# A change to a kernel

A Trainium2 kernel in raw Bass. Each change is traced through the code before it is run; then its result is given, and at the end why.

## The inputs

From the reference program:

~~~python
kernel_name = 'mk_gnn_resnorm_d2_gnn_r8_73d3f7'
~~~

The reference program's inputs, by name, type and shape:

~~~text
x: float32 [6250, 128]
src: int32 [106250]
dst: int32 [106250]
edge_type_40: int32 [106250]
edge_weight: float32 [106250]
L0_gnn_rFeatures: float32 [40, 128]
L0_gnn_relation_weights: float32 [40, 128, 128]
L0_gnn_loop_weight: float32 [128, 128]
L1_gnn_W1: float32 [128, 128]
L1_gnn_W2: float32 [128, 128]
L1_gnn_b1: float32 [1, 128]
L1_gnn_b2: float32 [1, 128]
~~~

## The kernel

This version passes the check below. Parts that the changes do not touch are left out, as marked.

~~~python
from contextlib import ExitStack
import concourse.bass as bass
from concourse import mybir
ALU = mybir.AluOpType
ACT = mybir.ActivationFunctionType
AX_X = mybir.AxisListType.X
F32 = mybir.dt.float32
F32R = mybir.dt.float32r
BF16 = mybir.dt.bfloat16
I32 = mybir.dt.int32
P = 128
TILE_EDGES = P
GROUP_TILES = 4
GROUP_EDGES = GROUP_TILES * TILE_EDGES
ITER_GROUPS = 4
SLOTS = ITER_GROUPS * GROUP_TILES
WINDOW = 64
TILE_WINDOW = 12
ITER_WINDOW = 136
LAGS = (6, 5)
# ... lines 21 to 26 stand in the diff
NO_TYPE = 1 << 10
NO_NODE = 1 << 20
# ... lines 29 to 31 left out
BANK = 512
def at_least(eng, sem, count):
    if not isinstance(count, int) or count > 0:
        eng.wait_ge(sem, count)
def build(nc, x, src, dst, edge_type, edge_weight, r_features, r_weights, loop_weight,
          w1, w2, b1, b2, out):
    N, D = x.shape
    E = src.shape[0]
    R = r_weights.shape[0]
    assert D == P
    NODE_TILES = -(-N // P)
    LAST_ROWS = N - (NODE_TILES - 1) * P
    NP = NODE_TILES * P
    GROUPS = -(-E // (ITER_GROUPS * GROUP_EDGES)) * ITER_GROUPS
    ITERS = GROUPS // ITER_GROUPS
    GROUP_BLOCKS = -(-GROUPS // P)
# ... lines 48 to 61 stand in the diff
    SPANS = 5
    with ExitStack() as ctx:
        def sb(name, shape, dt=F32):
            return ctx.enter_context(nc.sbuf_tensor(name, shape, dt))
        def sem(name):
# ... lines 67 to 74 stand in the diff
        joint_iota = sb("joint_iota", [P, JOINT])
        relation_w = sb("relation_w", [P, R * D])
        r_feat = sb("r_feat", [R, D])
# ... lines 78 to 84 left out
        E_SHAPE = [P, GROUPS, GROUP_TILES]
        e_joint = sb("e_joint", E_SHAPE)
        e_src = sb("e_src", E_SHAPE)
        e_type = sb("e_type", E_SHAPE)
# ... lines 89 to 98 left out
        sums = sb("sums", [P, 2, S_COLS])
        scratch = sums[:, :, :].rearrange("p s c -> p (s c)")
# ... lines 101 to 117 left out
        gathered_parts = sb("gathered_parts", [P, SLOTS, 2, D], F32R)
        gathered = sb("gathered", [P, SLOTS, D])
        x_in = [gathered[:, b * SPLIT_TILES:(b + 1) * SPLIT_TILES, :] for b in range(2)]
        x_parts = [gathered_parts[:, b * SPLIT_TILES:(b + 1) * SPLIT_TILES, :, :] for b in range(2)]
# ... lines 122 to 130 stand in the diff
        counts = counts_rows[0:R, :]
        node_x = sb("node_x", [P, D])
        count_tile = sb("count_tile", [R, P])
# ... lines 134 to 145 left out
        residual = sb("residual", [P, D])
# ... lines 147 to 158 stand in the diff
        base_in = sem("base_in")
        pad_set = sem("pad_set")
        consts_set = sem("consts_set")
# ... lines 162 to 176 left out
        tile_sums_ready = sem("tile_sums_ready")
        tile_added = sem("tile_added")
# ... lines 179 to 183 left out
        counts_ready = sem("counts_ready")
        counts_added = sem("counts_added")
# ... lines 186 to 189 left out
        products_ready = sem("products_ready")
# ... lines 191 to 200 stand in the diff
        gen_onehot_ready = sem("gen_onehot_ready")
        gen_sum_ready = sem("gen_sum_ready")
        gen_added = sem("gen_added")
        acc_cleared = sem("acc_cleared")
# ... lines 205 to 207 left out
        agg_ready = sem("agg_ready")
# ... lines 209 to 230 left out
        def group_no(layer, i, q):
# ... lines 232 to 237 stand in the diff
        prep_in = [f_joint, f_src, f_type, f_local, f_dst, raw_weight]
        prep_out = [e_joint, e_src, e_type, e_local, e_dst, e_weight]
# ... lines 240 to 246 left out
        def tile_count(i, k):
            return i * SLOTS + k + 1
        def run_fast(eng, lag, iteration, node_tile, finish, tile_first=False):
# ... lines 250 to 264 left out
        def run_fast_pairs(eng, lag, iteration, node_tile, finish):
            def pair(p, with_tiles):
                for s in range(2):
                    i = 2 * p + s
                    has_last = with_tiles and not (isinstance(i, int) and i == lag)
                    iteration(i, s, i - lag if with_tiles else None, i - lag - 1 if has_last else None)
            pair(0, False)
            with eng.Fori(1, lag // 2) as p:
                pair(p, False)
            pair(lag // 2, True)
            with eng.Fori(lag // 2 + 1, ITERS // 2) as p:
                pair(p, True)
            finish()
            for j in range(ITERS - lag, NODE_TILES):
                node_tile(j)
        def run_general(eng, iteration, node_tile):
            iteration(0)
            with eng.Fori(1, ITERS) as i:
                iteration(i)
            node_tile(0)
            with eng.Fori(1, NODE_TILES) as j:
                node_tile(j)
        block = ctx.enter_context(nc.Block())
        @block.sync
        def _(sp):
# ... lines 290 to 356 left out
            for layer in range(2):
                if layer == 1:
                    sp.wait_ge(x1_stored, 16 * NODE_TILES)
# ... lines 360 to 363 left out
            sp.wait_ge(out_stored, 16 * NODE_TILES)
        @block.gpsimd
        def _(pool):
# ... lines 367 to 369 left out
            nc.gpsimd.memset(raw_weight[1], 0.0).then_inc(pad_set, 1)
# ... lines 371 to 377 stand in the diff
                           allow_small_or_imprecise_dtypes=True).then_inc(consts_set, 1)
            nc.gpsimd.iota(joint_iota[:, :], pattern=[[1, JOINT]], base=0, channel_multiplier=0,
                           allow_small_or_imprecise_dtypes=True).then_inc(consts_set, 1)
# ... lines 381 to 398 stand in the diff
                        ).then_inc(gather_done[k], 16)
            for layer in range(2):
                if layer == 0:
# ... lines 402 to 407 stand in the diff
        @block.scalar
        def _(act):
# ... lines 410 to 414 left out
            def split_high(step):
                at_least(act, parts_stored[step % 2], 16 * (step // 2))
                act.wait_ge(x_loaded[step % 2], 16 * split_dmas(step))
                nc.scalar.copy(x_parts[step % 2][:, :, 0, :], x_in[step % 2][:, :, :]).then_inc(x_high_ready, 1)
# ... lines 419 to 429 left out
                    store_prep(n)
# ... lines 431 to 456 stand in the diff
                        at_least(act, joint_ready_act, n - 1)
                        key = e_joint[:, :, :].rearrange("p g q -> p (g q)")[:, bass.ds(i * SLOTS + k, 1)]
                        nc.scalar.activation(distance[:, :], joint_iota[:, :], ACT.Abs, bias=key,
                                             scale=-1.0).then_inc(distance_ready, 1)
                        act.wait_ge(distance_ready, n)
# ... lines 462 to 480 stand in the diff
                act.wait_ge(degree_ready, j + 1)
# ... lines 482 to 486 left out
                                     scale=degree_norm).then_inc(activated_ready, 1)
# ... lines 488 to 495 stand in the diff
            def node_tile1(j):
                act.wait_ge(proj_ready, tile_no(1, j))
                at_least(act, leaky_ready, j)
                nc.scalar.mul(squares[:, :], node_proj, SLOPE).then_inc(sloped_ready, 1)
# ... lines 500 to 502 left out
                act.wait_ge(squares_ready, j + 1)
# ... lines 504 to 512 stand in the diff
        @block.vector
        def _(dve):
            steps = [0]
            def step(ins):
                steps[0] += 1
                ins.then_inc(dve_prep, 1)
# ... lines 519 to 531 left out
            def edge_floats():
                dve.wait_ge(edges_in, 16 * 4 * (GROUP_BLOCKS + 1))
                for b in range(GROUP_BLOCKS):
                    nc.vector.tensor_copy(f_dst[b], raw_dst[b])
                    nc.vector.tensor_copy(f_src[b], raw_src[b])
                    ins = nc.vector.tensor_copy(f_type[b], raw_type[b])
                step(ins)
            def local_destinations():
                for b in range(GROUP_BLOCKS):
                    nc.vector.tensor_scalar(f_local[b], f_dst[b], f_dst[b][:, 0:1], None, ALU.subtract)
                    for q in range(GROUP_TILES):
                        tile = slice(q * P, (q + 1) * P)
                        ins = nc.vector.tensor_scalar(f_tile_local[b][:, tile], f_dst[b][:, tile],
                                                      f_dst[b][:, q * P:q * P + 1], None, ALU.subtract)
                step(ins)
                for b in range(GROUP_BLOCKS):
                    ins = nc.vector.scalar_tensor_tensor(f_joint[b], f_type[b], float(TILE_WINDOW), f_tile_local[b],
                                                         ALU.mult, ALU.add)
# ... lines 550 to 556 stand in the diff
                    nc.vector.tensor_reduce(span[:, b, 0:1], f_local[b], AX_X, ALU.min)
                    nc.vector.tensor_reduce(span[:, b, 3:4], f_tile_local[b], AX_X, ALU.min)
                    ins = nc.vector.tensor_tensor(span[:, b, 2:3], group_floor[:, b:b + 1], f_dst[b][:, 0:1],
                                                  ALU.subtract)
                step(ins)
                for b in range(GROUP_BLOCKS):
                    ins = nc.vector.tensor_reduce(span[:, b, 1:2], f_inside[b], AX_X, ALU.max)
                step(ins)
                for b in range(GROUP_BLOCKS):
                    ins = nc.vector.scalar_tensor_tensor(f_inside[b], f_tile_local[b], float(NO_NODE // 2),
# ... lines 567 to 615 left out
            step(nc.vector.tensor_tensor(over_sum[:, 2:3], over_sum[:, 1:2], offset_over[:, 1:2], ALU.add))
            nc.vector.tensor_scalar(general[:, :], over_sum[:, 2:3], 0.5, None, ALU.is_gt).then_inc(general_set, 1)
            dve.wait_ge(weights_in, 16 * 6)
# ... lines 619 to 631 stand in the diff
                    hot, window_iota[:, None, :].to_broadcast([P, GROUP_TILES, WINDOW]),
                    local[:, :, None].to_broadcast([P, GROUP_TILES, WINDOW]), ALU.is_equal)
            def make_weighted_onehot(i, q):
# ... lines 635 to 637 left out
                make_dst_onehot(g, hot).then_inc(onehot_eq, 1)
                weight = e_weight[:, bass.ds(g, 1), :].rearrange("p a q -> p (a q)")
                dve.wait_ge(onehot_eq, g + 1)
                nc.vector.tensor_tensor(hot, hot, weight[:, :, None].to_broadcast([P, GROUP_TILES, WINDOW]),
                                        ALU.mult).then_inc(onehot_ready, 1)
            def load_base(g):
# ... lines 644 to 657 stand in the diff
                dve.wait_ge(sums_ready, g + 1)
                at_least(dve, sums_added, g)
                near = acc[:, bass.ds(base, WINDOW)]
                nc.vector.tensor_tensor(near, near, psum[:, q, 0:WINDOW], ALU.add).then_inc(sums_added, 1)
            def iteration(i):
                for q in range(ITER_GROUPS):
                    make_weighted_onehot(i, q)
                    if not isinstance(i, int) or i > 0:
                        add_sums(i - 1, q)
# ... lines 667 to 671 left out
            def add_tile(i, s, k, offset):
                n = tile_count(i, k)
                dve.wait_ge(tile_sums_ready, n)
# ... lines 675 to 682 stand in the diff
                dve.wait_ge(iter_products_part, CLEAR_PARTS * (i + 1))
                at_least(dve, iter_added, i)
                near = acc[:, bass.ds(base, ITER_WINDOW)]
                nc.vector.tensor_tensor(near, near, psum[:, SUM_BANK, 0:ITER_WINDOW],
                                        ALU.add).then_inc(iter_added, 1)
# ... lines 688 to 695 stand in the diff
                        nc.vector.tensor_scalar(joint_onehot[:, k % ADD_LAG, :], joint_iota[:, :], key, None,
                                                ALU.is_equal).then_inc(joint_ready_dve, 1)
                    if k == 0 and not first:
# ... lines 699 to 715 stand in the diff
                    if k >= ADD_LAG:
                        add_tile(i, s, k - ADD_LAG, offsets[k - ADD_LAG])
                    elif not first:
# ... lines 719 to 729 stand in the diff
                last_j = last - LAGS[0]
                for k in range(ADD_LAG):
                    add_tile(last, 1, k + SLOTS - ADD_LAG, offsets[k])
# ... lines 733 to 740 stand in the diff
            def make_messages(g, q):
                for k in range(GROUP_TILES):
# ... lines 743 to 745 left out
                    nc.vector.tensor_tensor(residual[:, :], gathered_parts[:, slot, 0, :].bitcast(F32),
                                            gathered_parts[:, slot, 1, :].bitcast(F32),
                                            ALU.add).then_inc(parts_summed, 1)
# ... lines 749 to 751 left out
                    for r in range(R):
# ... lines 753 to 764 left out
                        else:
                            dve.wait_ge(message_step, n * R + r)
                            ins = nc.vector.scalar_tensor_tensor(message, product, mask, message,
                                                                 ALU.mult, ALU.add)
                        ins.then_inc(message_step, 1)
                dve.wait_ge(message_step, (g + 1) * GROUP_TILES * R)
# ... lines 771 to 774 left out
            def general_iteration(layer, i):
                this_iteration[0] = i
                for q in range(ITER_GROUPS):
                    g = i * ITER_GROUPS + q
                    if layer == 0:
# ... lines 780 to 788 stand in the diff
                        if isinstance(w, int) and w == 0:
                            nc.vector.tensor_copy(rel_dst[:, :], where).then_inc(gen_rel, 1)
                        else:
                            nc.vector.tensor_scalar(rel_dst[:, :], rel_dst[:, :], -float(WINDOW), None,
                                                    ALU.add).then_inc(gen_rel, 1)
                        dve.wait_ge(gen_rel, n + 1)
# ... lines 795 to 801 stand in the diff
                            hot, window_iota[:, None, :].to_broadcast([P, GROUP_TILES, WINDOW]),
                            rel_dst[:, :, None].to_broadcast([P, GROUP_TILES, WINDOW]), ALU.is_equal
                        ).then_inc(gen_eq, 1)
                        dve.wait_ge(gen_eq, n + 1)
                        if layer == 0:
                            nc.vector.tensor_scalar(rel_dst[:, :], rel_dst[:, :], 0.0, None,
                                                    ALU.add).then_inc(gen_onehot_ready, 1)
                        else:
                            weight = e_weight[:, bass.ds(g, 1), :].rearrange("p a q -> p (a q)")
                            nc.vector.tensor_tensor(hot, hot,
                                                    weight[:, :, None].to_broadcast([P, GROUP_TILES, WINDOW]),
                                                    ALU.mult).then_inc(gen_onehot_ready, 1)
# ... lines 814 to 820 stand in the diff
                        dve.nop(nofuse=True)
# ... lines 822 to 825 left out
                    dve.wait_ge(counts_ready if layer == 0 else sums_ready, group_no(0, i, q))
                    dve.nop(nofuse=True)
                    added = counts_added if layer == 0 else sums_added
                    nc.vector.tensor_copy(rel_dst[:, :], where_of(g)).then_inc(added, 1)
                    dve.wait_ge(added, group_no(0, i, q))
            def where_of(g):
                return e_dst[:, bass.ds(g, 1), :].rearrange("p a q -> p (a q)")
            def norm_stats(layer, j):
# ... lines 834 to 836 left out
            def norm_mean_var(layer, j):
# ... lines 838 to 840 left out
            def norm_eps(layer, j):
                dve.wait_ge(mean_var_ready, tile_no(layer, j))
                nc.vector.tensor_scalar(var_eps, mean_var[:, 1:2], LN_EPS, None, ALU.add).then_inc(var_eps_ready, 1)
            def norm_reciprocal(layer, j):
                dve.wait_ge(std_ready, tile_no(layer, j))
                nc.vector.reciprocal(rstd, std).then_inc(rstd_ready, 1)
            def norm_result(layer, j):
                dve.wait_ge(rstd_ready, tile_no(layer, j))
# ... lines 849 to 855 stand in the diff
            def take_bias(j):
                cols = acc[:, bass.ds(j * P, P)]
                dve.wait_ge(bias_ready, j + 1)
# ... lines 859 to 867 stand in the diff
            def add_residual(j):
                dve.wait_ge(activated_ready, j + 1)
                dve.wait_ge(node_loaded, 16 * (j + 1))
                nc.vector.tensor_tensor(residual[:, :], activated[:, :], node_x[:, :],
                                        ALU.add).then_inc(residual_ready, 1)
            def node_tile0(j):
                take_bias(j)
                degree_reciprocal(j)
                add_residual(j)
                layer_norm(0, j)
            def node_tile1(j):
                n = tile_no(1, j)
                cols = acc[:, bass.ds(j * P, P)]
# ... lines 881 to 893 left out
                nc.vector.scalar_tensor_tensor(residual[:, :], activated[:, :], inv_length, node_x[:, :],
                                               ALU.mult, ALU.add).then_inc(residual_ready, 1)
                layer_norm(1, j)
            def finish1():
                for q in range(ITER_GROUPS):
                    add_sums(ITERS - 1, q)
                dve.wait_ge(sums_added, GROUPS)
# ... lines 901 to 912 stand in the diff
                for q in range(GROUP_TILES):
                    ins = nc.tensor.transpose(psum[:, n % 8, q * P:(q + 1) * P],
                                              prep_in[a][b][:, q * P:(q + 1) * P], identity[:, :])
                ins.then_inc(prep_transposed, 1)
# ... lines 917 to 924 left out
            def group_sums(k0, hot, slots_ready):
                bank = k0 // GROUP_TILES % RING
                for k in range(GROUP_TILES):
                    slots_ready(k0 + k)
# ... lines 929 to 940 stand in the diff
                    at_least(pe, sums_added, group_no(0, i, q) - ITER_GROUPS)
                    group_sums(q * GROUP_TILES, onehot[:, q, :, :],
                               lambda k: pe.wait_ge(gather_done[k], 16 * (ITERS + i + 1))).then_inc(sums_ready, 1)
            def relations(i, s, r0, r1):
                for r in range(r0, r1):
                    ins = nc.tensor.matmul(psum[:, SUM_BANK, 0:ITER_WINDOW], relation_w[:, r * D:(r + 1) * D],
                                           sums[:, s, r * ITER_WINDOW:(r + 1) * ITER_WINDOW],
                                           start=(r == 0), stop=(r == R - 1))
                    if (r + 1) % (R // CLEAR_PARTS) == 0:
                        ins.then_inc(iter_products_part, 1)
            def iteration0(i, s, j, last_j):
                first = isinstance(i, int) and i == 0
# ... lines 953 to 955 left out
                for k in range(SLOTS):
# ... lines 957 to 962 left out
                        pe.wait_ge(joint_ready_act, i * len(ACT_ONEHOTS) + ACT_ONEHOTS.index(k) + 1)
# ... lines 964 to 979 stand in the diff
                            at_least(pe, iter_added, i - 1)
                        relations(i - 1, 1 - s, relation, relation + RELATIONS_BEHIND[k])
                        relation += RELATIONS_BEHIND[k]
            def finish0():
                pe.wait_ge(tile_added, TILES)
                pe.wait_ge(iter_added, ITERS - 1)
# ... lines 986 to 998 left out
            def general_iteration(layer, i):
                if isinstance(i, int) and layer == 0:
                    pe.wait_ge(relation_w_in, 16)
                for q in range(ITER_GROUPS):
                    g = i * ITER_GROUPS + q
                    for k in range(q * GROUP_TILES, (q + 1) * GROUP_TILES):
                        pe.wait_ge(gather_done[k], 16 * (layer * ITERS + i + 1))
                    if layer == 0:
                        messages(i, q)
                    def window(w):
# ... lines 1009 to 1011 left out
                        for k in range(GROUP_TILES):
                            ins = nc.tensor.matmul(psum[:, 0, 0:WINDOW], gathered[:, q * GROUP_TILES + k, :],
# ... lines 1014 to 1020 stand in the diff
                        window(w)
# ... lines 1022 to 1030 stand in the diff
                nc.tensor.matmul(node_bias, r_feat[:, :], count_tile[:, :], start=True, stop=True)
                nc.tensor.matmul(node_degree, count_tile[:, :], ones[0:R, 0:1],
                                 start=True, stop=True).then_inc(bias_ready, 1)
            def loop_product(j):
                pe.wait_ge(agg_ready, j + 1)
# ... lines 1036 to 1038 left out
            def node_tile0(j):
                bias_products(j)
                loop_product(j)
# ... lines 1042 to 1076 left out
~~~

## The check

Each version is built for the chip and then run in the instruction-level simulator with its race detector on. The run must end, and the outputs must be finite and agree with the reference within bounds. A version can fail by a data race, a semaphore race, a deadlock, NaN or inf, wrong values, a read of memory that it has not written, or a refusal by the build. The simulator fills memory that was never written with NaN and refuses most reads of bytes that still belong to an earlier tile.

## Change 1, to the kernel above

~~~diff
--- before.py
+++ after.py
@@ -21,6 +21,7 @@
 ADD_LAG = 8
 ACT_ONEHOTS = (1, 3, 5, 7, 9, 11, 13, 15)
 RELATIONS_BEHIND = {2: 3, 3: 3, 4: 4, 5: 3, 6: 3, 7: 4, 8: 3, 9: 3, 10: 4, 11: 3, 12: 3, 13: 4}
+ROW_PARTS = (4, 2)
 CLEAR_PARTS = 4
 CLEARS = {0: 0, 2: 1, 4: 2, 6: 3}
 SPLIT_TILES = 7
@@ -48,14 +49,15 @@
     ACC_COLS = NP + ITER_WINDOW
     TILES = ITERS * SLOTS
     JOINT = R * TILE_WINDOW
-    S_COLS = R * ITER_WINDOW
+    BLOCKS = R + 1
+    S_COLS = BLOCKS * ITER_WINDOW
     DVE_ONEHOTS = tuple(k for k in range(SLOTS) if k not in ACT_ONEHOTS)
     WINDOWS = -(-N // WINDOW)
     CHUNKS = R * D // BANK
     CHUNK_RELATIONS = BANK // D
     SPLIT_STEPS = NODE_TILES // SPLIT_TILES
     assert 2 * SPLIT_TILES <= SLOTS
-    assert JOINT <= BANK and sum(RELATIONS_BEHIND.values()) == R and R % CLEAR_PARTS == 0
+    assert BLOCKS * TILE_WINDOW <= BANK and sum(RELATIONS_BEHIND.values()) == R and R % CLEAR_PARTS == 0
     assert GROUPS == -(-E // GROUP_EDGES) and GROUP_BLOCKS == 2 and NODE_TILES % SPLIT_TILES == 0
     x_split = nc.dram_tensor("x_split", [N, 2 * D], F32, kind="Internal").ap()
     x1_rows = nc.dram_tensor("layer0_result", [N, D], F32, kind="Internal").ap()
@@ -67,8 +69,7 @@
             return ctx.enter_context(nc.semaphore(name))
         identity = sb("identity", [P, P])
         ones = sb("ones", [P, P])
-        zeros = sb("zeros", [P, P])
-        zeros_wide = sb("zeros_wide", [P, S_COLS // 20])
+        zeros_wide = sb("zeros_wide", [P, ITER_WINDOW])
         window_iota = sb("window_iota", [P, WINDOW])
         type_iota = sb("type_iota", [P, R])
         group_floor = sb("group_floor", [P, GROUP_BLOCKS])
@@ -122,9 +123,13 @@
         joint_onehot = sb("joint_onehot", [P, ADD_LAG, JOINT], F32R)
         distance = sb("distance", [P, JOINT])
         gather_rows = sb("gather_rows", [P, SLOTS], I32)
-        onehot = sb("onehot", [P, ITER_GROUPS, GROUP_TILES, WINDOW])
-        dst_onehot = sb("dst_onehot", [P, ITER_GROUPS, GROUP_TILES, WINDOW], BF16)
-        type_onehot = sb("type_onehot", [P, ITER_GROUPS, GROUP_TILES, R], BF16)
+        ONEHOTS = SLOTS * WINDOW
+        onehot = scratch[:, 0:ONEHOTS].rearrange("p (g q w) -> p g q w", g=ITER_GROUPS, q=GROUP_TILES)
+        type_onehot = sb("type_onehot", [P, SLOTS, P], BF16)
+        tile_local = sb("tile_local", [P, SLOTS])
+        tile_dst_onehot = sb("tile_dst_onehot", [P, SLOTS, TILE_WINDOW], BF16)
+        dst_onehot = scratch[:, ONEHOTS:ONEHOTS + GROUP_TILES * WINDOW // 2].bitcast(BF16).rearrange(
+            "p (q w) -> p q w", q=GROUP_TILES)
         rel_dst = sb("rel_dst", [P, GROUP_TILES])
         acc = sb("acc", [P, ACC_COLS])
         counts_rows = sb("counts", [P, ACC_COLS])
@@ -147,12 +152,11 @@
         result = sb("result", [P, D])
         psum = ctx.enter_context(nc.psum_tensor("psum", [P, 8, BANK], F32))
         RING = 4
-        SUM_BANK, NODE_BANK, COUNT_BANKS = 4, 6, (5, 7)
+        SUM_BANK, NODE_BANK, COUNT_BANK = 4, 6, 5
         node_bias = psum[:, NODE_BANK, 0:P]
         node_degree = psum[:, NODE_BANK, P:P + 1]
         node_proj = psum[:, NODE_BANK, 2 * P:3 * P]
-        def count_sums(q):
-            return psum[0:R, COUNT_BANKS[q % 2], 0:WINDOW]
+        count_sums = psum[0:R, COUNT_BANK, 0:WINDOW]
         weights_in = sem("weights_in")
         relation_w_in = sem("relation_w_in")
         edges_in = sem("edges_in")
@@ -191,10 +195,11 @@
         rows_ready = sem("rows_ready")
         gather_done = [sem(f"gather_done{k}") for k in range(SLOTS)]
         onehot_eq = sem("onehot_eq")
-        type_onehot_ready = sem("type_onehot_ready")
+        tile_local_ready = sem("tile_local_ready")
+        count_onehots_ready = sem("count_onehots_ready")
+        iter_counts_added = sem("iter_counts_added")
         onehot_ready = sem("onehot_ready")
         sums_ready = sem("sums_ready")
-        acc_added = sem("acc_added")
         sums_added = sem("sums_added")
         gen_rel = sem("gen_rel")
         gen_eq = sem("gen_eq")
@@ -232,6 +237,11 @@
             return layer * GROUPS + i * ITER_GROUPS + q + 1
         def tile_no(layer, j):
             return layer * NODE_TILES + j + 1
+        def row_parts(layer, i, h):
+            return layer * ROW_PARTS[0] * ITERS + ROW_PARTS[layer] * i + h + 1
+        def part_slots(layer, h):
+            size = SLOTS // ROW_PARTS[layer]
+            return range(h * size, (h + 1) * size)
         def split_dmas(step):
             return step // 2 + 1 + (step == SPLIT_STEPS - 1)
         PREP = [(a, b) for a in range(6) for b in range(GROUP_BLOCKS)]
@@ -371,7 +381,6 @@
             nc.gpsimd.memset(tile_base[:, :, :], 0).then_inc(pad_set, 1)
             nc.gpsimd.memset(ones[:, :], 1.0).then_inc(consts_set, 1)
             nc.gpsimd.memset(identity[:, :], 0.0).then_inc(consts_set, 1)
-            nc.gpsimd.memset(zeros[:, :], 0.0).then_inc(consts_set, 1)
             nc.gpsimd.iota(window_iota[:, :], pattern=[[1, WINDOW]], base=0, channel_multiplier=0,
                            allow_small_or_imprecise_dtypes=True).then_inc(consts_set, 1)
             nc.gpsimd.iota(type_iota[:, :], pattern=[[1, R]], base=0, channel_multiplier=0,
@@ -381,18 +390,19 @@
             nc.gpsimd.iota(group_floor[:, :], pattern=[[P // ITER_GROUPS * P, GROUP_BLOCKS]],
                            base=-P * (LAGS[1] - 1), channel_multiplier=P // ITER_GROUPS,
                            allow_small_or_imprecise_dtypes=True).then_inc(consts_set, 1)
-            pool.wait_ge(consts_set, 7)
+            pool.wait_ge(consts_set, 6)
             nc.gpsimd.affine_select(out=identity[:, :], in_=identity[:, :], compare_op=ALU.not_equal, fill=1.0,
                                     base=0, pattern=[[-1, P]], channel_multiplier=1).then_inc(consts_set, 1)
             nc.gpsimd.memset(acc[:, :], 0.0).then_inc(acc_cleared, 1)
             nc.gpsimd.memset(counts_rows[:, :], 0.0).then_inc(acc_cleared, 1)
+            nc.gpsimd.memset(type_onehot[:, :, :], 0.0).then_inc(acc_cleared, 1)
             def iteration(layer, i):
                 rows, slots = (x_split, gathered_parts[:, :, :, :].rearrange("p s a d -> p s (a d)").bitcast(F32)
                                ) if layer == 0 else (x1_rows, gathered[:, :, :])
-                for h in range(2):
-                    pool.wait_ge(rows_ready, 2 * (layer * ITERS + i) + h + 1)
+                for h in range(ROW_PARTS[layer]):
+                    pool.wait_ge(rows_ready, row_parts(layer, i, h))
                     pool.nop(nofuse=True)
-                    for k in range(h * SLOTS // 2, (h + 1) * SLOTS // 2):
+                    for k in part_slots(layer, h):
                         nc.gpsimd.indirect_dma_start(
                             slots[:, k, :], None, rows,
                             bass.IndirectOffsetOnAxis(ap=gather_rows[:, k:k + 1], axis=0),
@@ -402,6 +412,10 @@
                     for step in (SPLIT_STEPS - 2, SPLIT_STEPS - 1):
                         pool.wait_ge(parts_stored[step % 2], 16 * split_dmas(step))
                 else:
+                    pool.wait_ge(agg_ready, NODE_TILES - 3)
+                    nc.gpsimd.memset(acc[:, 0:(NODE_TILES - 3) * P], 0.0).then_inc(acc_cleared, 1)
+                    pool.wait_ge(agg_ready, NODE_TILES)
+                    nc.gpsimd.memset(acc[:, (NODE_TILES - 3) * P:ACC_COLS], 0.0).then_inc(acc_cleared, 1)
                     pool.wait_ge(x1_stored, 16 * NODE_TILES)
                 with pool.Fori(0, ITERS) as i:
                     iteration(layer, i)
@@ -431,26 +445,34 @@
             act.wait_ge(prep_stored_dve, len(PREP) // 2)
             act.wait_ge(zeros_wide_set, 1)
             def write_rows(layer, i, h):
+                slots = part_slots(layer, h)
+                groups = len(slots) // GROUP_TILES
                 if layer == 0:
-                    at_least(act, tile_sums_ready, tile_count(i, (h + 1) * SLOTS // 2 - 1) - SLOTS)
+                    at_least(act, tile_sums_ready, tile_count(i, slots[-1]) - SLOTS)
                 else:
                     at_least(act, tile_sums_ready, TILES)
-                    at_least(act, sums_ready, group_no(0, i, 2 * h + 1) - ITER_GROUPS)
-                nc.scalar.copy(gather_rows[:, h * SLOTS // 2:(h + 1) * SLOTS // 2].rearrange(
-                    "p (g q) -> p g q", q=GROUP_TILES),
-                    e_src[:, bass.ds(i * ITER_GROUPS + 2 * h, 2), :]).then_inc(rows_ready, 1)
+                    at_least(act, sums_ready, group_no(0, i, groups * (h + 1) - 1) - ITER_GROUPS)
+                nc.scalar.copy(gather_rows[:, slots[0]:slots[-1] + 1].rearrange("p (g q) -> p g q", q=GROUP_TILES),
+                               e_src[:, bass.ds(i * ITER_GROUPS + groups * h, groups), :]).then_inc(rows_ready, 1)
             def iteration0(i, s, j, last_j):
                 for k in range(SLOTS):
                     if k == 0:
                         write_rows(0, i, 0)
+                        write_rows(0, i, 1)
                         if j is not None:
-                            copy_counts((i - 1) * ITER_GROUPS, j)
+                            copy_counts(iter_counts_added, i - 1, j)
+                    if k in (4, 8):
+                        write_rows(0, i, k // 4 + 1)
                     if k in CLEARS:
                         part = CLEARS[k]
                         at_least(act, iter_products_part, CLEAR_PARTS * (i - 2) + part + 1)
-                        cols = sums[:, s, part * S_COLS // CLEAR_PARTS:(part + 1) * S_COLS // CLEAR_PARTS]
-                        nc.scalar.mul(cols.rearrange("p (a c) -> p a c", c=S_COLS // 20),
-                                      zeros_wide[:, None, :].to_broadcast([P, 20 // CLEAR_PARTS, S_COLS // 20]),
+                        first, end = part * R // CLEAR_PARTS, (part + 1) * R // CLEAR_PARTS
+                        if part == CLEAR_PARTS - 1:
+                            at_least(act, iter_counts_added, i - 1)
+                            end = BLOCKS
+                        cols = sums[:, s, first * ITER_WINDOW:end * ITER_WINDOW]
+                        nc.scalar.mul(cols.rearrange("p (a c) -> p a c", c=ITER_WINDOW),
+                                      zeros_wide[:, None, :].to_broadcast([P, end - first, ITER_WINDOW]),
                                       1.0).then_inc(sums_cleared, 1)
                     if k in ACT_ONEHOTS:
                         n = i * len(ACT_ONEHOTS) + ACT_ONEHOTS.index(k) + 1
@@ -462,19 +484,17 @@
                         at_least(act, tile_sums_ready, tile_count(i, k) - ADD_LAG)
                         nc.scalar.activation(joint_onehot[:, k % ADD_LAG, :], distance[:, :], ACT.Relu,
                                              bias=1.0, scale=-1.0).then_inc(joint_ready_act, 1)
-                    if k == SLOTS // 2 - 1:
-                        write_rows(0, i, 1)
-                    if last_j is not None and k == 8:
+                    if last_j is not None and k == 10:
                         norm_sqrt(0, last_j)
-                    if j is not None and k == 11:
+                    if j is not None and k == 12:
                         degree_sqrt(j)
                     if j is not None and k == 15:
                         project_relu(j)
             def iteration(layer, i):
-                for h in range(2):
+                for h in range(ROW_PARTS[layer]):
                     write_rows(layer, i, h)
-            def copy_counts(done, j):
-                at_least(act, counts_added, done)
+            def copy_counts(added, done, j):
+                act.wait_ge(added, done)
                 at_least(act, bias_ready, j)
                 nc.scalar.copy(count_tile[:, :], counts[:, bass.ds(j * P, P)]).then_inc(count_tile_ready, 1)
             def degree_sqrt(j):
@@ -488,8 +508,8 @@
             def norm_sqrt(layer, j):
                 act.wait_ge(var_eps_ready, tile_no(layer, j))
                 nc.scalar.activation(std, var_eps, ACT.Sqrt).then_inc(std_ready, 1)
-            def node_tile0(j):
-                copy_counts(GROUPS, j)
+            def node_tile0(added, done, j):
+                copy_counts(added, done, j)
                 degree_sqrt(j)
                 project_relu(j)
                 norm_sqrt(0, j)
@@ -504,9 +524,11 @@
                 nc.scalar.activation(length, square_sum, ACT.Sqrt).then_inc(length_ready, 1)
                 norm_sqrt(1, j)
             fast_or_general(act, nc.scalar,
-                            lambda: run_fast_pairs(act, LAGS[0], iteration0, node_tile0,
+                            lambda: run_fast_pairs(act, LAGS[0], iteration0,
+                                                   lambda j: node_tile0(iter_counts_added, ITERS, j),
                                                    lambda: norm_sqrt(0, ITERS - 1 - LAGS[0])),
-                            lambda: run_general(act, lambda i: iteration(0, i), node_tile0))
+                            lambda: run_general(act, lambda i: iteration(0, i),
+                                                lambda j: node_tile0(counts_added, GROUPS, j)))
             fast_or_general(act, nc.scalar,
                             lambda: run_fast(act, LAGS[1], lambda i: iteration(1, i), node_tile1, lambda: None),
                             lambda: run_general(act, lambda i: iteration(1, i), node_tile1))
@@ -550,7 +572,7 @@
                 ins.then_inc(floats_ready, 1)
                 dve.wait_ge(floats_ready, 1)
             def find_spans():
-                dve.wait_ge(consts_set, 8)
+                dve.wait_ge(consts_set, 7)
                 for b in range(GROUP_BLOCKS):
                     nc.vector.scalar_tensor_tensor(f_inside[b], f_local[b], float(NO_NODE // 2), f_local[b],
                                                    ALU.is_lt, ALU.mult)
@@ -619,13 +641,25 @@
             step(nc.vector.tensor_tensor(loop_plus_i[:, :], loop_w[:, :], identity[:, :], ALU.add))
             step(nc.vector.tensor_tensor(b12_sb[:, :], b1_sb[:, :], b2_sb[:, :], ALU.add))
             dve.wait_ge(prep_stored_act, len(PREP) // 2)
-            dve.wait_ge(acc_cleared, 2)
-            def make_type_onehot(g, q):
-                kind = e_type[:, bass.ds(g, 1), :].rearrange("p a q -> p (a q)")
+            dve.wait_ge(acc_cleared, 3)
+            def make_type_onehot(i, h):
+                tiles = slice(h * SLOTS // 2, (h + 1) * SLOTS // 2)
+                groups = bass.ds(i * ITER_GROUPS + h * ITER_GROUPS // 2, ITER_GROUPS // 2)
+                kind = e_type[:, groups, :].rearrange("p g q -> p (g q)")
+                joint = e_joint[:, groups, :].rearrange("p g q -> p (g q)")
+                nc.vector.scalar_tensor_tensor(tile_local[:, tiles], kind, -float(TILE_WINDOW), joint,
+                                               ALU.mult, ALU.add).then_inc(tile_local_ready, 1)
                 nc.vector.tensor_tensor(
-                    type_onehot[:, q, :, :], type_iota[:, None, :].to_broadcast([P, GROUP_TILES, R]),
-                    kind[:, :, None].to_broadcast([P, GROUP_TILES, R]), ALU.is_equal
-                ).then_inc(type_onehot_ready, 1)
+                    type_onehot[:, tiles, 0:R], type_iota[:, None, :].to_broadcast([P, SLOTS // 2, R]),
+                    kind[:, :, None].to_broadcast([P, SLOTS // 2, R]), ALU.is_equal)
+            def make_tile_dst_onehot(i, h):
+                tiles = slice(h * SLOTS // 2, (h + 1) * SLOTS // 2)
+                dve.wait_ge(tile_local_ready, 2 * i + h + 1)
+                nc.vector.tensor_tensor(
+                    tile_dst_onehot[:, tiles, :],
+                    window_iota[:, None, 0:TILE_WINDOW].to_broadcast([P, SLOTS // 2, TILE_WINDOW]),
+                    tile_local[:, tiles, None].to_broadcast([P, SLOTS // 2, TILE_WINDOW]),
+                    ALU.is_equal).then_inc(count_onehots_ready, 1)
             def make_dst_onehot(g, hot):
                 local = e_local[:, bass.ds(g, 1), :].rearrange("p a q -> p (a q)")
                 return nc.vector.tensor_tensor(
@@ -644,14 +678,13 @@
                 return nc.values_load_multi_w_load_instructions(
                     group_base[0:1, bass.ds(g, 1)], engines=(mybir.EngineType.DVE,), min_val=0, max_val=N - 1,
                     skip_runtime_bounds_check_because="group_base is clamped to these bounds")[1][0]
-            def add_counts(i, q):
-                g = i * ITER_GROUPS + q
-                base = load_base(g)
-                dve.wait_ge(counts_ready, g + 1)
-                at_least(dve, counts_added, g)
-                near = counts[:, bass.ds(base, WINDOW)]
-                nc.vector.tensor_tensor(near, near, count_sums(q),
-                                        ALU.add).then_inc(counts_added, 1)
+            def add_counts(i, s):
+                base = load_base(i * ITER_GROUPS)
+                dve.wait_ge(tile_added, (i + 1) * SLOTS)
+                at_least(dve, iter_counts_added, i)
+                near = counts[:, bass.ds(base, ITER_WINDOW)]
+                nc.vector.tensor_tensor(near, near, sums[0:R, s, R * ITER_WINDOW:S_COLS],
+                                        ALU.add).then_inc(iter_counts_added, 1)
             def add_sums(i, q):
                 g = i * ITER_GROUPS + q
                 base = load_base(g)
@@ -675,8 +708,8 @@
                 if k == 0:
                     dve.wait_ge(sums_cleared, CLEAR_PARTS * (i + 1))
                 at_least(dve, tile_added, n - 1)
-                near = sums[:, s, :].rearrange("p (r n) -> p r n", r=R)[:, :, bass.ds(offset, TILE_WINDOW)]
-                tile_sums = psum[:, k % RING, 0:JOINT].rearrange("p (r n) -> p r n", r=R)
+                near = sums[:, s, :].rearrange("p (r n) -> p r n", r=BLOCKS)[:, :, bass.ds(offset, TILE_WINDOW)]
+                tile_sums = psum[:, k % RING, 0:BLOCKS * TILE_WINDOW].rearrange("p (r n) -> p r n", r=BLOCKS)
                 nc.vector.tensor_tensor(near, near, tile_sums, ALU.add).then_inc(tile_added, 1)
             def add_iteration(i):
                 base = load_base(i * ITER_GROUPS)
@@ -688,8 +721,6 @@
             def iteration0(i, s, j, last_j):
                 first = isinstance(i, int) and i == 0
                 for k in range(SLOTS):
-                    q = k // GROUP_TILES
-                    g = i * ITER_GROUPS + q
                     if k in DVE_ONEHOTS:
                         at_least(dve, tile_sums_ready, tile_count(i, k) - ADD_LAG)
                         key = e_joint[:, :, :].rearrange("p g q -> p (g q)")[:, bass.ds(i * SLOTS + k, 1)]
@@ -699,17 +730,21 @@
                         offsets = load_offsets(i - 1, 1)
                     if k == ADD_LAG:
                         offsets = load_offsets(i, 0)
-                    if k % GROUP_TILES == 1:
-                        at_least(dve, counts_ready, group_no(0, i, q) - ITER_GROUPS)
-                        make_type_onehot(g, q)
-                    if k % GROUP_TILES == 3:
-                        make_dst_onehot(g, dst_onehot[:, q, :, :]).then_inc(onehot_ready, 1)
-                    if k == 10 and j is not None:
-                        take_bias(j)
-                    if k == 13 and j is not None:
-                        degree_reciprocal(j)
+                    half, place = divmod(k, SLOTS // 2)
+                    if place == 1:
+                        at_least(dve, tile_sums_ready, tile_count(i, k + SLOTS // 2 - 2) - SLOTS)
+                        make_type_onehot(i, half)
+                    if place == 3:
+                        make_tile_dst_onehot(i, half)
+                    if k == 9 and not first:
+                        add_counts(i - 1, 1 - s)
+                    if j is not None:
+                        if k == 10:
+                            take_bias(j)
+                        if k == 14:
+                            degree_reciprocal(j)
                     if last_j is not None:
-                        if k == 1:
+                        if k == 3:
                             add_residual(last_j)
                         if k in NORM_STEPS:
                             NORM_STEPS[k](0, last_j)
@@ -719,11 +754,6 @@
                         add_tile(i - 1, 1 - s, k + SLOTS - ADD_LAG, offsets[k])
                     if k == 5 and (not isinstance(i, int) or i >= 2):
                         add_iteration(i - 2)
-                    if k % GROUP_TILES == 3:
-                        if q >= 2:
-                            add_counts(i, q - 2)
-                        elif not first:
-                            add_counts(i - 1, q + 2)
             def finish0():
                 last = ITERS - 1
                 offsets = load_offsets(last, 1)
@@ -733,8 +763,7 @@
                     if k == 1:
                         add_residual(last_j)
                         layer_norm(0, last_j)
-                for q in range(2, ITER_GROUPS):
-                    add_counts(last, q)
+                add_counts(last, 1)
                 add_iteration(last - 1)
                 add_iteration(last)
                 dve.wait_ge(iter_added, ITERS)
@@ -780,9 +809,9 @@
                         make_messages(g, q)
                         kind = e_type[:, bass.ds(g, 1), :].rearrange("p a q -> p (a q)")
                         nc.vector.tensor_tensor(
-                            type_onehot[:, 0, :, :], type_iota[:, None, :].to_broadcast([P, GROUP_TILES, R]),
-                            kind[:, :, None].to_broadcast([P, GROUP_TILES, R]), ALU.is_equal
-                        ).then_inc(type_onehot_ready, 1)
+                            type_onehot[:, 0:GROUP_TILES, 0:R],
+                            type_iota[:, None, :].to_broadcast([P, GROUP_TILES, R]),
+                            kind[:, :, None].to_broadcast([P, GROUP_TILES, R]), ALU.is_equal)
                     def window(w):
                         n = (layer * GROUPS + g) * WINDOWS + w
                         where = e_dst[:, bass.ds(g, 1), :].rearrange("p a q -> p (a q)")
@@ -795,7 +824,7 @@
                         hot = onehot[:, 0, :, :]
                         if layer == 0:
                             nc.vector.tensor_tensor(
-                                dst_onehot[:, 0, :, :],
+                                dst_onehot[:, :, :],
                                 window_iota[:, None, :].to_broadcast([P, GROUP_TILES, WINDOW]),
                                 rel_dst[:, :, None].to_broadcast([P, GROUP_TILES, WINDOW]), ALU.is_equal)
                         nc.vector.tensor_tensor(
@@ -814,7 +843,7 @@
                         dve.wait_ge(gen_sum_ready, n + 1)
                         if layer == 0:
                             near = counts[:, bass.ds(w * WINDOW, WINDOW)]
-                            nc.vector.tensor_tensor(near, near, count_sums(0), ALU.add)
+                            nc.vector.tensor_tensor(near, near, count_sums, ALU.add)
                         near = acc[:, bass.ds(w * WINDOW, WINDOW)]
                         nc.vector.tensor_tensor(near, near, psum[:, 0, 0:WINDOW], ALU.add).then_inc(gen_added, 1)
                         dve.wait_ge(gen_added, n + 1)
@@ -849,7 +878,7 @@
                 at_least(dve, x1_stored if layer == 0 else out_stored, 16 * j)
                 nc.vector.tensor_scalar(result[:, :], residual[:, :], mean_var[:, 0:1], rstd,
                                         ALU.subtract, ALU.mult).then_inc(result_ready, 1)
-            NORM_STEPS = {3: norm_stats, 5: norm_mean_var, 7: norm_eps, 11: norm_reciprocal, 12: norm_result}
+            NORM_STEPS = {5: norm_stats, 7: norm_mean_var, 9: norm_eps, 13: norm_reciprocal, 15: norm_result}
             def layer_norm(layer, j):
                 for k in sorted(NORM_STEPS):
                     NORM_STEPS[k](layer, j)
@@ -859,9 +888,6 @@
                 at_least(dve, proj_ready, j)
                 nc.vector.tensor_tensor(agg_t[:, :], cols, node_bias, ALU.add).then_inc(agg_ready, 1)
                 nc.vector.tensor_scalar(degree, node_degree, 1.0, None, ALU.max).then_inc(degree_ready, 1)
-                dve.wait_ge(agg_ready, j + 1)
-                dve.nop(nofuse=True)
-                nc.vector.tensor_copy(cols, zeros[:, :])
             def degree_reciprocal(j):
                 dve.wait_ge(root_ready, j + 1)
                 nc.vector.reciprocal(degree_norm, degree_root).then_inc(norm_ready, 1)
@@ -901,12 +927,13 @@
             fast_or_general(dve, nc.vector,
                             lambda: run_fast_pairs(dve, LAGS[0], iteration0, node_tile0, finish0),
                             lambda: run_general(dve, lambda i: general_iteration(0, i), node_tile0))
+            dve.wait_ge(acc_cleared, 5)
             fast_or_general(dve, nc.vector,
                             lambda: run_fast(dve, LAGS[1], iteration, node_tile1, finish1),
                             lambda: run_general(dve, lambda i: general_iteration(1, i), node_tile1))
         @block.tensor
         def _(pe):
-            pe.wait_ge(consts_set, 8)
+            pe.wait_ge(consts_set, 7)
             pe.wait_ge(floats_ready, 1)
             for n, (a, b) in enumerate(PREP):
                 at_least(pe, prep_stored_dve if n % 2 else prep_stored_act, (n - 8) // 2 + 1)
@@ -929,12 +956,12 @@
                     ins = nc.tensor.matmul(psum[:, bank, 0:WINDOW], gathered[:, k0 + k, :], hot[:, k, :],
                                            start=(k == 0), stop=(k == GROUP_TILES - 1))
                 return ins
-            def group_counts(q):
-                for k in range(GROUP_TILES):
-                    ins = nc.tensor.matmul(count_sums(q),
-                                           type_onehot[:, q, k, :], dst_onehot[:, q, k, :],
-                                           start=(k == 0), stop=(k == GROUP_TILES - 1))
-                return ins
+            def tile_sums(k):
+                for part in range(2):
+                    nc.tensor.matmul(psum[:, k % RING, 0:JOINT], gathered_parts[:, k, part, :],
+                                     joint_onehot[:, k % ADD_LAG, :], start=(part == 0), stop=(part == 1))
+                return nc.tensor.matmul(psum[:, k % RING, JOINT:JOINT + TILE_WINDOW], type_onehot[:, k, :],
+                                        tile_dst_onehot[:, k, :], start=True, stop=True)
             def iteration(i):
                 for q in range(ITER_GROUPS):
                     pe.wait_ge(onehot_ready, group_no(1, i, q))
@@ -964,16 +991,9 @@
                     else:
                         pe.wait_ge(joint_ready_dve, i * len(DVE_ONEHOTS) + DVE_ONEHOTS.index(k) + 1)
                     at_least(pe, tile_added, tile_count(i, k) - RING)
-                    for part in range(2):
-                        ins = nc.tensor.matmul(psum[:, k % RING, 0:JOINT], gathered_parts[:, k, part, :],
-                                               joint_onehot[:, k % ADD_LAG, :], start=(part == 0),
-                                               stop=(part == 1))
-                    ins.then_inc(tile_sums_ready, 1)
-                    if k % GROUP_TILES == GROUP_TILES - 1:
-                        q = k // GROUP_TILES
-                        pe.wait_ge(onehot_ready, group_no(0, i, q))
-                        at_least(pe, counts_added, group_no(0, i, q) - 2)
-                        group_counts(q).then_inc(counts_ready, 1)
+                    if k % (SLOTS // 2) == 0:
+                        pe.wait_ge(count_onehots_ready, 2 * i + k // (SLOTS // 2) + 1)
+                    tile_sums(k).then_inc(tile_sums_ready, 1)
                     if not first and k in RELATIONS_BEHIND:
                         if relation == 0:
                             pe.wait_ge(tile_added, i * SLOTS)
@@ -1014,7 +1034,9 @@
                                                    onehot[:, 0, k, :], start=(k == 0),
                                                    stop=(k == GROUP_TILES - 1))
                         if layer == 0:
-                            ins = group_counts(0)
+                            for k in range(GROUP_TILES):
+                                ins = nc.tensor.matmul(count_sums, type_onehot[:, k, 0:R], dst_onehot[:, k, :],
+                                                       start=(k == 0), stop=(k == GROUP_TILES - 1))
                         ins.then_inc(gen_sum_ready, 1)
                     window(0)
                     with pe.Fori(1, WINDOWS - 1) as w:
@@ -1022,9 +1044,9 @@
                     window(WINDOWS - 1)
                     nc.tensor.matmul(psum[:, 1, 0:WINDOW], gathered[:, q * GROUP_TILES, :], onehot[:, 0, 0, :],
                                      start=True, stop=True).then_inc(counts_ready if layer == 0 else sums_ready, 1)
-                    if layer == 0 and q % 2:
+                    if layer == 0:
                         nc.tensor.matmul(psum[:, 2, 0:WINDOW], gathered[:, q * GROUP_TILES, :],
-                                         onehot[:, 0, 0, :], start=True, stop=True).then_inc(tile_sums_ready, SLOTS // 2)
+                                         onehot[:, 0, 0, :], start=True, stop=True).then_inc(tile_sums_ready, GROUP_TILES)
             def bias_products(j):
                 pe.wait_ge(count_tile_ready, j + 1)
                 at_least(pe, activated_ready, j)
~~~

### Trace

1. The hunks in order:
- Constants: `ROW_PARTS`; `BLOCKS = R + 1`, `S_COLS = BLOCKS * ITER_WINDOW`, a new assert.
- Buffers: `zeros` goes and `zeros_wide` becomes [P, 136]. `onehot` and `dst_onehot` become views of `scratch` (`sums`). `type_onehot` becomes [P,16,128] BF16. `tile_local` and `tile_dst_onehot` are new.
- PSUM: one `COUNT_BANK` 5.
- Semaphores: `type_onehot_ready` and `acc_added` go; `tile_local_ready`, `count_onehots_ready` and `iter_counts_added` come.
- Helpers `row_parts`, `part_slots`.
- Pool: `consts_set` 8 to 7, a memset of `type_onehot`, row parts, two clears of `acc` before layer 1.
- ACT: `write_rows` in four parts, clears by block, `copy_counts` on `iter_counts_added`, shifted places.
- DVE: one-hots per half, `add_counts` per iteration, `add_tile` over 41 blocks, node steps moved, the zeroing of `cols` removed, `acc_cleared` waits of 3 and 5.
- PE: `tile_sums` with a third matmul; `group_counts` and its waits removed; general path adapted.

2. Sizes. `RELATIONS_BEHIND` sums to 3+3+4+3+3+4+3+3+4+3+3+4 = 40, so R = 40, JOINT = 480, BLOCKS = 41 and 41*12 = 492 <= 512. S_COLS = 5576. SBUF bytes per partition: removed onehot 4096, dst 2048, type 1280, zeros 512, zeros_wide 1088, total 9024. Added: type 4096, tile_local 64, tile_dst 384, zeros_wide 544, sums growth 2*136*4 = 1088, total 6176. Space shrinks.

3. Does the third matmul damage the tile's sums? It writes columns 480..491 with `start=True`, after `stop=(part == 1)`. The Trainium skill's PSUM page states that the first-matmul flag clears bits in the bank and not data; the 480-column group is already complete. The output has 128 partitions because `type_onehot[:, k, :]` has 128 columns. Columns 40..127 are zeros from Pool's memset, covered by `dve.wait_ge(acc_cleared, 3)` before any count one-hot. BF16 operands with fp32 output are legal, and the count appears in partitions 0..39 of block 40.

4. Is `type_onehot` overwritten while PE reads it? At k = 1 the wait is tile_count(i,7)-16 = 16(i-1)+8, which is tile 7 of the last iteration; at k = 9 it is tile_count(i,15)-16 = 16i, tile 15. Halves 0..7 and 8..15 are free. `dve.wait_ge(tile_local_ready, 2 * i + h + 1)` covers the read of `tile_local`, and -12*type + joint gives the local destination exactly. PE waits `count_onehots_ready` 2i+1 at k = 0 and 2i+2 at k = 8, and the increment stands on the later DVE instruction, on a strict FIFO queue.

5. Do those waits form a cycle in layer 0? PE (i,0) needs DVE k = 3 of iteration i. DVE up to there waits at most for tile (i-1,11), whose ring wait is tile (i-1,7), added at DVE k = 15 of i-1. PE (i,8) needs DVE k = 11, which follows waits for (i-1,15) and (i,3). PE tile 3 needs tile_added 16i, reached at DVE k = 7. No cycle.

6. Counts. `add_counts(i-1)` at k = 9 follows the adds of tiles 8..15 at k = 0..7. ACT at iteration i waits for i-1 increments, so iterations 0..i-2 are in. Can the add of i-1 meet ACT's read of tile j = i-6? `group_floor` is 32g-512, so a fast-path base is at least 128(i-5), where tile j ends. Disjoint. The last clear part takes 30..40 and waits `iter_counts_added` i-1, i.e. the read of i-2 in the same buffer. Closed.

7. Row parts. Layer 0: at i = 1, h = 3 gives rows_ready 4+3+1 = 8, and ACT has made 8. Layer 1 starts at 4*ITERS+1. The slots are freed by tile 3, 7, 11, 15 waits of the iteration before. ACT at k = 8 waits for (i-1,15), whose ring wait is (i-1,11), added at DVE k = 3. Agreed.

8. Node steps. DVE k = 9 makes `var_eps`, ACT k = 10 takes the root, DVE k = 13 reads it. DVE k = 10 makes `degree`, ACT k = 12, DVE k = 14. Every step waits on an earlier place. PE's own places for bias and loop products are left out.

9. `acc` clears. Pool waits `agg_ready` NT-3, so tile NT-4 is taken. Any later fast-path add at that point has base at least 128(j+1) = 128(NT-3), outside the first memset. The second follows all NT tiles. Increments reach 3+2 = 5, matching `dve.wait_ge(acc_cleared, 5)`.

10. `onehot` over `sums`: layer 1 writes it after `dve.wait_ge(iter_added, ITERS)`, so relation products are finished, and ACT's clears were awaited by `sums_cleared`. No overlap.

11. Now the waits belonging to the removed blocks. Removed from DVE's `iteration0`: `make_dst_onehot(g, dst_onehot[:, q, :, :]).then_inc(onehot_ready, 1)`. It ran four times an iteration, GROUPS times in layer 0. Removed from PE: `pe.wait_ge(onehot_ready, group_no(0, i, q))`. Does another user of `onehot_ready` remain? Yes, PE's layer 1 `iteration`: `pe.wait_ge(onehot_ready, group_no(1, i, q))`, unchanged, with `return layer * GROUPS + i * ITER_GROUPS + q + 1`. For i = 0, q = 0 that is GROUPS+1.

12. What supplies that count? `make_weighted_onehot` ends in `ALU.mult).then_inc(onehot_ready, 1)`, once per group of layer 1. Before the change: GROUPS from layer 0 plus one gives GROUPS+1, exact. Now layer 0 gives 0: the new one-hots increment `tile_local_ready` and `count_onehots_ready`, and `finish0` is wholly printed with no increment of it. Lines 635 to 637 are left out, but the old arithmetic (2*GROUPS at the last group) leaves them no regular increment.

13. By hand in layer 1: DVE i = 0 makes onehots 1..4. At i = 1, q = 0 it makes at most the fifth, then `add_sums(0, 0)` waits `sums_ready` 1. PE stands before its first `group_sums`, waiting for GROUPS+1, with GROUPS between 129 and 256 because GROUP_BLOCKS is 2. `onehot_ready` stays at 5 or less. ACT's later row copies wait for `sums_ready` too. Even all GROUPS increments would leave PE one short.

14. General path: its windows use `gen_onehot_ready`, not this counter, and `tile_sums_ready` now gains 4 per group, matching the four row parts. It escapes this fault, but spans that fit are what the fast path serves.

15. Weighing: layer 0 closes in steps 3 to 9, with no race met earlier. The layer 1 stall is certain on every schedule of the fast path. The forecast is a hang at PE's first wait of layer 1; the only way around it would be inputs that select the general path.

Verdict before the run: it deadlocks (chance of passing: 4 in 100).

### Result

The version deadlocked.

~~~text
DeadlockException: Deadlock detected!
simulate(): machine quiescent with 5 timeline(s) still parked — deadlock:
  Core 0: PE waits for DVE, DVE waits for PE.
  The program has branches, so an instruction said to be still to come may never run.
  Core 0: PE is stuck at I-13674 (EventSemaphore, just before kernel.py:956): onehot_ready (Sem158) is 4 and must be >= 209. DVE I-9609 (TensorTensor, kernel.py:675) would add 1, but comes 4 instructions after I-14647, where DVE is stuck; 11 more instructions would add to it.
  Core 0: DVE is stuck at I-14647 (FusedRegOps, just before kernel.py:665): sums_ready (Sem159) is 0 and must be >= 1. PE I-13681 (Matmult, kernel.py:956) would add 1, but comes 4 instructions after I-13674, where PE is stuck; 23 more instructions would add to it.
  Core 0: PL is stuck at I-279 (EventSemaphore, just before kernel.py:406): rows_ready (Sem137) is 210 and must be >= 211. ACT I-1571 (TensorCopy, kernel.py:455) would add 1, but comes 1 instruction after I-14361, where ACT is stuck; 9 more instructions would add to it.
  Core 0: ACT is stuck at I-14361 (FusedRegOps, just before kernel.py:455): sums_ready (Sem159) is 0 and must be >= 2. PE I-13681 (Matmult, kernel.py:956) would add 1, but comes 4 instructions after I-13674, where PE is stuck; 23 more instructions would add to it.
  Core 0: SP is stuck at I-142 (DMACopy, kernel.py:366): result_ready (Sem190) is 49 and must be >= 50. DVE I-9806 (TensorScalarPtr, kernel.py:879) would add 1, but comes 84 instructions after I-14647, where DVE is stuck; 5 more instructions would add to it.
~~~

## Trying a fix

Steps 11 to 13 found it: PE's `onehot_ready` is 4 against 209, so GROUPS is 208. A repair can drop layer 0's share from the target. `group_no(0, i, q)` does so without bringing back removed increments; no other printed wait uses `group_no(1, ...)`.

~~~diff
--- before.py
+++ after.py
@@ -965,5 +965,5 @@
             def iteration(i):
                 for q in range(ITER_GROUPS):
-                    pe.wait_ge(onehot_ready, group_no(1, i, q))
+                    pe.wait_ge(onehot_ready, group_no(0, i, q))
                     at_least(pe, sums_added, group_no(0, i, q) - ITER_GROUPS)
                     group_sums(q * GROUP_TILES, onehot[:, q, :, :],
~~~

DVE's four increments of iteration 0 now meet PE's targets 1 to 4. PE then raises `sums_ready`, which frees DVE, ACT and through it Pool; the last target is 208, the number of layer 1 increments. Later increments follow the counted ones on DVE, so the lower target brings no semaphore race. The remaining risk is a fault in layer 1 that the stall hid, around the `onehot` view or the `acc` clears, and values never yet compared. Chance of passing: 88 in 100.

The patched version passed the check.

The run confirms that the lower target ends the stall and that layer 1's values agree with the reference on this input's fast path; the patched version was not run on a chip. The patch cures the fault: each target now equals the number of layer 1 one-hots up to and including the one that PE is about to read. It gives up no overlap and no part of the change, and no other printed place needs mending. The general path, with its smaller `tile_sums_ready` steps, stays unproven.

## Why change 1 failed

The rule comes from the code: a wait for a count can be met only if the increments left in the program reach it. A target that carries an earlier phase's total as an offset is right only while that phase makes exactly that many.

Before the change, layer 0's `make_dst_onehot` increments supplied the offset in `group_no(1, i, q)`, one per group, so each layer 1 wait named the one-hot that PE was about to read.

The debugging page of the Trainium skill lists unsatisfiable semaphore waits as a cause of hangs, so a chip would hang too (not run).

The trace in hindsight. The forecast was right, by the right cause. Steps 11 and 12 decided it, and step 13 drew the stall from them.

Step 5 is false in "follows waits for (i-1,15) and (i,3)". The one-hots at DVE k = 11 precede that place's `add_tile` of tile 3, so the latest tile of iteration i awaited before them is (i,2). No cycle follows either way.

Step 13 left open whether the fifth one-hot is made. The message says no: DVE stops before it. That wait likely lies in the lines left out, on which step 12 also leaned. The deadlock and the pass of the patched version settle that this input took the fast path in layer 1, step 14's doubt.

To carry over. When a change adds or removes increments of a semaphore in one phase, recompute every wait on that semaphore, in that phase or a later one, whose threshold counts them, also where the count enters only as an offset.
